# Rebalancing the on-chip rings: a fifth adjacency-tile slot, shorter rings for byte marks and returning partial sums, and a separate ring constant for the general path

A Trainium2 kernel in raw Bass, reviewed for correctness before it was run.

## The reference

~~~python
import numpy as np
import jax
import jax.numpy as jnp
def _softmax(x, axis=-1):
    return jax.nn.softmax(x, axis=axis)
def _gelu(x):
    return jax.nn.gelu(x, approximate=True)
def _silu(x):
    return jax.nn.silu(x)
def _sigmoid(x):
    return jax.nn.sigmoid(x)
def _layernorm(x, axis=-1, eps=1e-5):
    m = jnp.mean(x, axis=axis, keepdims=True)
    v = jnp.var(x, axis=axis, keepdims=True)
    return (x - m) / jnp.sqrt(v + eps)
def _scatter_add(tgt, idx, src, axis=0):
    return tgt.at[idx].add(src)
def _segment_sum(src, seg, n):
    return jax.ops.segment_sum(src, seg, n)
kernel_name = 'mk_adj_preln_d2_adj_128_b20718'
def setup_inputs(seed: int = 0):
    np.random.seed(seed)
    _w = jnp.asarray
    def _rec_inputs():
        import jax
        import jax.numpy as jnp
        _gk = jax.random.key(seed)
        x = -0.0005207 + 1.001 * jax.random.normal(jax.random.fold_in(_gk, 1), (8192, 128), jnp.float32)
        _a = jax.random.bernoulli(jax.random.fold_in(_gk, 2), 0.000488281, (8192, 8192))
        _a = jnp.logical_or(_a, jnp.swapaxes(_a, -1, -2))
        _a = jnp.logical_or(_a, jnp.eye(8192, dtype=bool))
        _af = _a.astype(jnp.float32)
        adj = _af
        return x, adj
    x, adj = _rec_inputs()
    def _L0_gnn_setup():
        import jax, jax.numpy as jnp
        import numpy as np
        N = 16384
        U = 128
        AVG_DEGREE = 32
        key = jax.random.key(seed)
        kx, ka, kw = jax.random.split(key, 3)
        x = jax.random.normal(kx, (N, U), dtype=jnp.float32)
        adj = (jax.random.uniform(ka, (N, N)) < AVG_DEGREE / N).astype(jnp.float32)
        W = jax.random.normal(kw, (U, U), dtype=jnp.float32) * 0.05
        b = jnp.zeros((U,), dtype=jnp.float32)
        return {'x': x, 'adj': adj, 'W': W, 'b': b}
    _L0_gnn_all = _L0_gnn_setup()
    _L0_gnn_in = {k: v for k, v in _L0_gnn_all.items() if k in ('W', 'b', )}
    del _L0_gnn_all
    def _L1_gnn_setup():
        import jax, jax.numpy as jnp
        import numpy as np
        N = 8192
        D_IN = 128
        D_OUT = 128
        key = jax.random.key(seed)
        k1, k2, k3, k4 = jax.random.split(key, 4)
        x = jax.random.normal(k1, (N, D_IN), dtype=jnp.float32)
        adj = jax.random.uniform(k2, (N, N), dtype=jnp.float32)
        W = jax.random.normal(k3, (D_OUT, D_IN), dtype=jnp.float32) * (1.0 / np.sqrt(D_IN))
        b = jax.random.normal(k4, (D_OUT,), dtype=jnp.float32) * 0.01
        return {'x': x, 'adj': adj, 'W': W, 'b': b}
    _L1_gnn_all = _L1_gnn_setup()
    _L1_gnn_in = {k: v for k, v in _L1_gnn_all.items() if k in ('W', 'b', )}
    del _L1_gnn_all
    return {
        "x": x,
        "adj": adj,
        "L0_gnn_W": _L0_gnn_in["W"],
        "L0_gnn_b": _L0_gnn_in["b"],
        "L1_gnn_W": _L1_gnn_in["W"],
        "L1_gnn_b": _L1_gnn_in["b"],
    }
def reference(x, adj, L0_gnn_W, L0_gnn_b, L1_gnn_W, L1_gnn_b):
    import jax
    import jax.numpy as jnp
    def _L0_gnn_ref(x, adj, W, b):
        import jax, jax.numpy as jnp
        import numpy as np
        N = 16384
        U = 128
        AVG_DEGREE = 32
        adj = jax.lax.stop_gradient(adj)
        neigh1 = adj @ x
        x1 = jax.nn.swish(neigh1 @ W + b)
        neigh2 = adj @ x1
        x2 = jax.nn.swish(neigh2 @ W + b)
        return x2
    def _L1_gnn_ref(x, adj, W, b):
        import jax, jax.numpy as jnp
        import numpy as np
        N = 8192
        D_IN = 128
        D_OUT = 128
        a_hat = adj + jnp.eye(adj.shape[0], dtype=adj.dtype)
        d_inv_sqrt = jnp.sum(a_hat, axis=1) ** (-0.5)
        a_norm = a_hat * d_inv_sqrt[:, None] * d_inv_sqrt[None, :]
        out = a_norm @ x
        out = out @ W.T + b
        return out
    h = jnp.maximum(_layernorm(x, axis=-1), 0.0)
    x = x + _L0_gnn_ref(h, adj, L0_gnn_W, L0_gnn_b)
    h = jnp.maximum(_layernorm(x, axis=-1), 0.0)
    x = x + _L1_gnn_ref(h, adj, L1_gnn_W, L1_gnn_b)
    return x
_drawn_inputs = setup_inputs
def setup_inputs(seed=0):
    import zlib
    import numpy as np
    out = dict(_drawn_inputs(seed))
    spreads = {'L0_gnn_b': (0.0, 0.1)}
    factors = {'L1_gnn_b': 25.821}
    for name, (base, spread) in spreads.items():
        noise = np.random.default_rng([zlib.crc32(name.encode()), seed]).standard_normal(out[name].shape)
        drawn = base * np.exp(spread * noise) if base else spread * noise
        out[name] = jnp.asarray(drawn.astype(out[name].dtype))
    for name, factor in factors.items():
        out[name] = (out[name] * factor).astype(out[name].dtype)
    return out
~~~

## The kernel before

This version passed the check below.

Parts that the change does not touch are left out, as marked.

~~~python
import numpy as np
import concourse.bass as bass
from concourse import mybir
from contextlib import ExitStack
F32 = mybir.dt.float32
I32 = mybir.dt.int32
ALU = mybir.AluOpType
ACT = mybir.ActivationFunctionType
AX = mybir.AxisListType
F16 = mybir.dt.float16
E4 = mybir.dt.float8e4
E5 = mybir.dt.float8e5
U8 = mybir.dt.uint8
U32 = mybir.dt.uint32
U16 = mybir.dt.uint16
P = 128
N = 8192
D = 128
NB = N // P
CW = 512
CB = CW // P
NC = N // CW
TB = 4
TC = NB // TB
RING = 4
EPS = 1e-5
MAGIC = float(0x5F3759DF)
HUGE = 3e38
UB = 2 * TB
UC = NB // UB
WORDS = CW // 4
GB = 2
GC = UC // GB
GT = GB * UB // TB
MARK_RING = 8
TILE = TB * CW
MARK = 16.0
MARK_WORD = 0x10101010
MARK_BIT = 4
ONE_LOG = 5
ONE = 2.0 ** -ONE_LOG
LO = 64.0
H_SCALE = 4096.0
BIT = {0: 3, 4: 2, 2: 1, 6: 0, 1: 7, 5: 6, 3: 5, 7: 4}
NORM_PARTS = [16, 16, 32]
H_PART = 8
SUM_BOUND = 93000.0
KEPT = 3
KEPT_AFTER = (4, 5, 5, 6, 7, 7, 8, 9, 9, 10, 11, 11)
COUNT_STEPS = 11
SUMS_OUT_AFTER = 2
PROJECT_AFTER = 4
BIAS_AFTER = 7
SIGMOID_AFTER = 8
GATE_AFTER = 10
HIGH_AFTER = 11
LOW_AFTER = 14
COUNT_FROM = 2
KEPT_UNPACK_AFTER = 4
EARLY_OUT_LAG = 2
SECOND_ORDER = (3, 0, 4, 1, 5, 2, 6, 15, 7, 14, 8, 13, 9, 12, 10, 11)
THIRD_UNITS = ((0, 1), (2, 3), (6, 7), (4, 5))
PART_SLOTS = 8
def second_pieces(n):
    if n < KEPT:
        return [((UC - 1,), False)]
    first = n - 1
    units = list(range(first // 2, UC))
    return [(tuple(units[a:a + 2]), a == 0 and first % 2 == 1) for a in range(0, len(units), 2)]
class Piece:
    def __init__(self, step, n, units, half):
        self.step, self.n, self.units, self.half = step, n, units, half
    def blocks(self):
        for g, u in enumerate(self.units):
            for k in range(TB if self.half and g == 0 else 0, UB):
                yield u * UB + k, g, k
PIECES = [Piece(k, n, units, half) for k, n in enumerate(SECOND_ORDER) for units, half in second_pieces(n)]
PIECES += [Piece(NC + n, n, units, False) for n in range(NC) for units in THIRD_UNITS]
FIRST_PIECE = [min(m for m, piece in enumerate(PIECES) if piece.step == k) for k in range(2 * NC)] + [len(PIECES)]
PART_RANK = {n: r for r, n in enumerate(n for n in SECOND_ORDER if n >= KEPT)}
def project_blocks():
    sizes = [sum(len(list(piece.blocks())) for piece in PIECES if piece.step == k) for k in range(2 * NC)]
    at = [6]
    for k in range(1, 2 * NC):
        at.append(min(max(6, PROJECT_GAP - (sizes[k - 1] - at[k - 1])), sizes[k] - 2))
    return at
PROJECT_GAP = 28
PROJECT_BLOCK = project_blocks()
MADE_AT = {n: k for k, n in enumerate(SECOND_ORDER)}
def chain(dve, step, start):
    count = [start]
    def link(ins):
        ins.then_inc(step, 1)
        count[0] = count[0] + 1
        dve.wait_ge(step, count[0])
    return link
RSQRT_STEPS = 11
SCALE_STEPS = 5 + RSQRT_STEPS
def rsqrt(nc, link, v, r, a):
    link(nc.vector.tensor_scalar(r.bitcast(I32), v.bitcast(I32), 1, None, ALU.logical_shift_right))
    link(nc.vector.tensor_scalar(r.bitcast(I32), r.bitcast(I32), -1.0, MAGIC, ALU.mult, ALU.add))
    for _ in range(3):
        link(nc.vector.scalar_tensor_tensor(a, r, -0.5, r, ALU.mult, ALU.mult))
        link(nc.vector.tensor_tensor(a, a, v, ALU.mult))
        link(nc.vector.scalar_tensor_tensor(r, a, 1.5, r, ALU.add, ALU.mult))
def norm_scales(nc, link, stats, total, var, rstd, tmp):
    st = stats.rearrange("p (j s) -> p j s", s=6)
    tot = total.rearrange("p (j s) -> p j s", s=2)
    link(nc.vector.tensor_tensor(tot, st[:, :, 1:3], st[:, :, 4:6], ALU.add))
    link(nc.vector.tensor_tensor(tmp, st[:, :, 1], st[:, :, 4], ALU.subtract))
    link(nc.vector.scalar_tensor_tensor(tmp, tmp, 0.25, tmp, ALU.mult, ALU.mult))
    link(nc.vector.scalar_tensor_tensor(var, tot[:, :, 1], 1.0 / D, tmp, ALU.mult, ALU.add))
    link(nc.vector.tensor_scalar(var, var, EPS, None, ALU.add))
    rsqrt(nc, link, var, rstd, tmp)
class GeneralSignals:
    def __init__(self, sem):
        self.x_in = [sem(f"g_x_in{q}") for q in range(4)]
        self.tile_in = [sem(f"g_tile_in{s}") for s in range(RING)]
        self.tile_mm, self.tile_red, self.degstep = sem("g_tile_mm"), sem("g_tile_red"), sem("g_degstep")
        self.degacc_done, self.own_ready = sem("g_degacc_done"), sem("g_own_ready")
        self.nT_ready, self.z_done, self.zb_ready = sem("g_nT_ready"), sem("g_z_done"), sem("g_zb_ready")
        self.sig_ready, self.node_ready, self.gated = sem("g_sig_ready"), sem("g_node_ready"), sem("g_gated")
        self.xch_in = [sem("g_xch_in0"), sem("g_xch_in1")]
        self.xn_ready = sem("g_xn_ready")
        self.xn_out = [sem("g_xn_out0"), sem("g_xn_out1")]
        self.stat_done, self.scale_step, self.rs_done = sem("g_stat_done"), sem("g_scale_step"), sem("g_rs_done")
        self.stats_ready, self.xb_ready, self.out_ready = sem("g_stats_ready"), sem("g_xb_ready"), sem("g_out_ready")
        self.out_done = [sem("g_out_done0"), sem("g_out_done1")]
        self.neigh_done, self.ln_stat, self.ln_step = sem("g_neigh_done"), sem("g_ln_stat"), sem("g_ln_step")
        self.ln_ready, self.h_ready, self.deg_done = sem("g_ln_ready"), sem("g_h_ready"), sem("g_deg_done")
        self.dcol_done, self.dinv_step = sem("g_dcol_done"), sem("g_dinv_step")
def program(nc, x, adj, w0, b0, w1t, b1, out):
    adj_t = adj.rearrange("(t p) n -> t p n", p=P)
    x_v = x.rearrange("(j p) d -> p j d", p=P)
    out_v = out.rearrange("(j p) d -> p j d", p=P)
    ctx = ExitStack()
    with ctx:
        def sb(name, shape, dt=F32):
            return ctx.enter_context(nc.sbuf_tensor(name, shape, dt))
        def pb(name):
            return ctx.enter_context(nc.psum_tensor(name, [P, CW], F32))
        def sem(name):
            return ctx.enter_context(nc.semaphore(name))
        xn_dram = nc.dram_tensor("xn_scratch", [N, D], F32, kind="Internal").ap()
        part_dram = nc.dram_tensor("part_scratch", [(NC - KEPT) * P, CW], F32, kind="Internal").ap()
# ... lines 146 to 148 left out
        node_b = sb("node_b", [P, NB * D])
        ring = sb("ring", [P, RING * TILE])
        bits = sb("bits", [P, NC * UC * WORDS], U32)
        marks = sb("marks", [P, MARK_RING * TILE], U8)
        unused = sb("unused", [P, TILE], U8)
        kept_marks = sb("kept_marks", [P, KEPT * CB * CW], U8)
# ... lines 155 to 190 left out
        degtile = xch[:, CW:2 * CW]
        acc_ps = [pb("acc0_ps"), pb("acc1_ps")]
        early_ps = pb("early_ps")
        kept_ps = [pb(f"kept{n}_ps") for n in range(KEPT)]
# ... lines 195 to 197 left out
        G = GeneralSignals(sem)
        x_in = [sem(f"x_in{u}") for u in range(len(NORM_PARTS))]
        w_in = sem("w_in")
        tile_in = [sem(f"tile_in{s}") for s in range(RING)]
        ones_set, ident_zero, ident_set, ident8_set, row_zero = (
            sem("ones_set"), sem("ident_zero"), sem("ident_set"), sem("ident8_set"), sem("row_zero"))
        ln_stat, ln_step, ln_ready = sem("ln_stat"), sem("ln_step"), sem("ln_ready")
        hy_ready, hhi_ready, h_ready = sem("hy_ready"), sem("hhi_ready"), sem("h_ready")
        marked, counted, tile_mm = sem("marked"), sem("counted"), sem("tile_mm")
        pack4_ready, pack2_ready, bits_ready = sem("pack4_ready"), sem("pack2_ready"), sem("bits_ready")
        count_step, counted16, dcol_done, deg_done = sem("count_step"), sem("counted16"), sem("dcol_done"), sem("deg_done")
# ... lines 209 to 212 left out
        zs_ready, yn_ready, hi_ready, node_ready = sem("zs_ready"), sem("yn_ready"), sem("hi_ready"), sem("node_ready")
        early_ready, part_out, part_in = sem("early_ready"), sem("part_out"), [sem(f"part_in{q}") for q in range(PART_SLOTS)]
        kept_unpacked, kept_used = sem("kept_unpacked"), sem("kept_used")
        unpacked, own_unpacked, own_added, slot_used = sem("unpacked"), sem("own_unpacked"), sem("own_added"), sem("slot_used")
# ... lines 217 to 223 left out
        settled = sem("settled")
        node_a16, node_b16 = node_a[:, :].bitcast(F16), node_b[:, :].bitcast(F16)
        bits_v = bits[:, :].rearrange("p (c u w) -> p c u w", c=NC, u=UC)
        kept_v = kept_marks[:, :].bitcast(U32).rearrange("p (n q w) -> p n q w", n=KEPT, q=CB)
        def blocks(buf, first, n):
            return buf[:, bass.ds(first * D, n * D)]
        def hi_of(node, j, n=1):
            return node[:, j * D:(j + n) * D]
        def lo_of(node, j, n=1):
            return node[:, (NB + j) * D:(NB + j + n) * D]
        def b3(ap):
            return ap.rearrange("p (j d) -> p j d", d=D)
        def bias(which):
            return b_sb[:, which * D:(which + 1) * D].unsqueeze(1).to_broadcast([P, CB, D])
        def half(buf, par):
            return buf[:, par * CW:(par + 1) * CW]
        def slot(i):
            return ring[:, (i % RING) * TILE:(i % RING + 1) * TILE]
        def mark_tile(g):
            return marks[:, (g % MARK_RING) * TILE:(g % MARK_RING + 1) * TILE]
        def part_slot(n):
            q = PART_RANK[n] % PART_SLOTS
            return parts_in[:, q * CW:(q + 1) * CW]
        def unpack_bit(dst, src, k):
            shift = ALU.logical_shift_left if BIT[k] < MARK_BIT else ALU.logical_shift_right
            return nc.vector.tensor_scalar(dst, src, abs(MARK_BIT - BIT[k]), MARK_WORD, shift, ALU.bitwise_and)
        def branch(eng, fast, general):
            eng.wait_ge(flag_ready, 1)
            found = eng.value_load(flag[0:1, 0:1], min_val=0, max_val=1)
            with eng.If(found == 0):
                fast()
            with eng.Else():
                for par in range(2):
                    eng.wait_ge(out_done[par], 16 * NC // 2)
                general()
        def chunks(eng, body):
            body(0, 0)
            with eng.Fori(1, NC // 2) as turn:
                body(turn, 1)
        block = ctx.enter_context(nc.Block())
        @block.sync
        def _(sp):
            def load_x(a, n, arrived):
                sp.dma_start(b3(node_b[:, a * D:(a + n) * D]), x_v[:, a:a + n, :]).then_inc(arrived, 16)
            def load_tile(g):
                sp.dma_start(slot(g), adj_t[g, :, :]).then_inc(tile_in[g % RING], 16)
            load_x(0, NORM_PARTS[0], x_in[0])
            load_tile(0)
            sp.dma_start(w_sb[:, 0:D], w0).then_inc(w_in, 16)
            sp.dma_start(w_sb[:, D:2 * D], w1t).then_inc(w_in, 16)
            sp.dma_start(b_sb[:, 0:D], b0.to_broadcast([P, D])).then_inc(w_in, 16)
            sp.dma_start(b_sb[:, D:2 * D], b1.to_broadcast([P, D])).then_inc(w_in, 16)
            load_x(NORM_PARTS[0], NORM_PARTS[1], x_in[1])
            load_tile(1)
            load_tile(2)
            load_x(NORM_PARTS[0] + NORM_PARTS[1], NORM_PARTS[2], x_in[2])
            load_tile(3)
            for g in range(RING, NC * TC):
                sp.wait_ge(marked, g - RING + 1)
                sp.wait_ge(counted, g - RING + 1)
                load_tile(g)
            sp.wait_ge(tile_mm, NC * TC)
            sp.wait_ge(bits_ready, NC * GC)
            for k, n in enumerate(SECOND_ORDER):
                par = k % 2
                if k >= 2:
                    sp.wait_ge(xn_ready, k - 1)
                sp.dma_start(b3(half(xch, par)), x_v[:, n * CB:(n + 1) * CB, :]).then_inc(xch_in[par], 16)
                if n >= KEPT:
                    sp.wait_ge(part_out, 16 * (n - KEPT + 1))
                    before = [k2 for k2, n2 in enumerate(SECOND_ORDER) if n2 >= KEPT and PART_RANK[n2] == PART_RANK[n] - PART_SLOTS]
                    if before:
                        sp.wait_ge(nT_ready, NC + before[0] + 1)
                    sp.dma_start(part_slot(n), part_v[n - KEPT, :, :]).then_inc(part_in[PART_RANK[n] % PART_SLOTS], 16)
            for n in range(NC):
                par = n % 2
                if n < 2:
                    sp.wait_ge(xn_ready, NC - 1 + n)
                    sp.wait_ge(xn_out[0], 16 * NC // 2)
                    sp.wait_ge(xn_out[1], 16 * NC // 2)
                else:
                    sp.wait_ge(out_ready, n - 1)
                sp.dma_start(b3(half(xch, par)), xn_v[:, n * CB:(n + 1) * CB, :]).then_inc(xch_in[par], 16)
            def general():
                for q in range(4):
                    load_x(q * 16, 16, G.x_in[q])
                for p in range(3):
                    def body(turn, least):
                        first = least == 0
                        for par in range(2):
                            c = turn * 2 + par
                            for i in range(TC):
                                g = c * TC + i + NC * TC * p
                                if not (p == 0 and first and par == 0 and i < RING):
                                    sp.wait_ge(G.tile_mm, g - RING + 1)
                                    if p == 0 or (p == 1 and first and par == 0 and i < RING):
                                        sp.wait_ge(G.tile_red, g - RING + 1)
                                sp.dma_start(slot(i), adj_t[bass.ds(c * TC + i, 1), :, :].rearrange("o p n -> p (o n)")
                                             ).then_inc(G.tile_in[i % RING], 16)
                    chunks(sp, body)
            branch(sp, lambda: sp.wait_ge(flag_ready, 1), general)
        @block.gpsimd
        def _(pool):
            nc.gpsimd.memset(ident[:, :], 0.0).then_inc(ident_zero, 1)
            pool.wait_ge(ident_zero, 1)
            nc.gpsimd.affine_select(out=ident[:, :], in_=ident[:, :], compare_op=ALU.not_equal, fill=1.0, base=0,
                                    pattern=[[-1, P]], channel_multiplier=1).then_inc(ident_set, 1)
            for part in range(NB // H_PART):
                pool.wait_ge(hy_ready, part + 1)
                nc.gpsimd.tensor_scalar(hi_of(node_a16, part * H_PART, H_PART), blocks(node_b, part * H_PART, H_PART),
                                        1.0, 1.0, ALU.mult, ALU.mult).then_inc(hhi_ready, 1)
            for k, n in enumerate(SECOND_ORDER):
                pool.wait_ge(hi2_ready, k + 1)
                nc.gpsimd.tensor_tensor(lo_of(node_a16, n * CB, CB), y[:, :], hi_of(node_a16, n * CB, CB),
                                        ALU.subtract).then_inc(node2_ready, 1)
            def general():
                def body(turn, least):
# ... lines 341 to 348 left out
            branch(pool, lambda: pool.wait_ge(flag_ready, 1), general)
        @block.tensor
        def _(pe):
            def settle():
                pe.sem_inc(settled, 1)
            def project(t, w):
# ... lines 355 to 360 left out
                for b in range(CB):
                    o = (t % 2) * CW + b * P
                    last = nc.tensor.matmul(z_ps[:, b * D:(b + 1) * D], nT[:, o:o + P], w, start=True, stop=True)
                last.then_inc(z_done, 1)
            def degree_columns(t):
# ... lines 366 to 368 left out
                for b in range(CB):
                    last = nc.tensor.matmul(deg_ps[:, b:b + 1], count16[:, b * P:(b + 1) * P], ones16[:, :], start=True, stop=True)
                last.then_inc(dcol_done, 1)
            def early(c, i, m):
                into = kept_ps[2] if c == 2 else early_ps
                for q in range(TB):
                    j = i * TB + q
                    byte = m[:, q * CW:(q + 1) * CW]
                    nc.tensor.matmul(into[:, :], hi_of(node_b16, j), byte.bitcast(E4), start=(j == 0), stop=False)
                    last = nc.tensor.matmul(into[:, :], lo_of(node_b16, j), byte.bitcast(E5), start=False,
                                            stop=(c > 2 and j == (c - 1) * CB - 1))
                return last
            def kept_block(c, n, q):
                j = (c - 2) * CB + q
                byte = kept_marks[:, (n * CB + q) * CW:(n * CB + q + 1) * CW]
                nc.tensor.matmul(kept_ps[n][:, :], hi_of(node_b16, j), byte.bitcast(E4), start=(j == 0), stop=False)
                return nc.tensor.matmul(kept_ps[n][:, :], lo_of(node_b16, j), byte.bitcast(E5), start=False, stop=False)
            pe.wait_ge(ones_set, 3)
            pe.wait_ge(w_in, 64)
            for c in range(NC):
# ... lines 389 to 391 left out
                for i in range(TC):
# ... lines 393 to 403 left out
                    if c >= 2 and i <= c - 2:
# ... lines 405 to 410 left out
                        last = early(c, i, m)
                    last.then_inc(tile_mm, 1)
                    if c == 0 and i == 12:
                        pe.wait_ge(wsq_ready, 1)
                        nc.tensor.matmul(wsum_ps, ones[:, :], wsq, start=True, stop=True).then_inc(wsum_done, 1)
                    if c == 1 and i == 7:
                        pe.wait_ge(s_ready, 1)
                        nc.tensor.matmul(scol_ps, s_row[:, :], first_row[:, :], start=True, stop=True).then_inc(s_col_done, 1)
                    if c >= 1 and i == PROJECT_AFTER:
                        project(c - 1, w_sb[:, 0:D])
# ... lines 421 to 431 left out
            for m, piece in enumerate(PIECES):
# ... lines 433 to 435 left out
                first_of_step, last_of_step = m == FIRST_PIECE[k], m + 1 == FIRST_PIECE[k + 1]
                into = kept_ps[n] if second and n < KEPT else acc_ps[k % 2]
                node, low = (node_b16, E5) if second else (node_a16, E4)
                if k == NC + 6 and first_of_step:
                    pe.wait_ge(differ_ready, 1)
                    nc.tensor.matmul(differ_ps, ones[:, :], flag_f[:, :], start=True, stop=True).then_inc(differ_sum, 1)
                pe.wait_ge(unpacked, m + 1)
                if first_of_step and k >= 2:
# ... lines 444 to 448 left out
                for at, (j, g, k8) in enumerate(piece_blocks):
# ... lines 450 to 455 left out
                    o = (g * UB + k8) * CW
                    byte = slot(m).bitcast(U8)[:, o:o + CW]
                    opens = first_of_step and at == 0 and not (second and n < KEPT)
                    closes = last_of_step and at == len(piece_blocks) - 1
                    nc.tensor.matmul(into[:, :], hi_of(node, j), byte.bitcast(E4), start=opens, stop=False)
                    last = nc.tensor.matmul(into[:, :], lo_of(node, j), byte.bitcast(low), start=False, stop=closes)
                    if of_step == PROJECT_BLOCK[k]:
                        project(NC + k - 1, w_sb[:, 0:D] if k <= NC else w_sb[:, D:2 * D])
# ... lines 464 to 470 left out
            def general():
                def g_project(t, par, p, first):
                    pe.wait_ge(G.nT_ready, t + 1)
                    if not (first and p == 0):
                        pe.wait_ge(G.zb_ready, t)
                    w = w_sb[:, 0:D] if p < 2 else w_sb[:, D:2 * D]
                    for b in range(CB):
                        last = nc.tensor.matmul(z_ps[:, b * D:(b + 1) * D], nT[:, par * CW + b * P:par * CW + (b + 1) * P], w,
                                                start=True, stop=True)
                    last.then_inc(G.z_done, 1)
                    if p == 0:
                        pe.wait_ge(G.degacc_done, t + 1)
                        if not first:
                            pe.wait_ge(G.deg_done, t)
                        for b in range(CB):
                            last = nc.tensor.matmul(deg_ps[:, b:b + 1], degacc[:, par * CW + b * P:par * CW + (b + 1) * P],
                                                    ones[:, 0:1], start=True, stop=True)
                        last.then_inc(G.dcol_done, 1)
                for p in range(3):
                    h = node_b if p == 1 else node_a
                    def body(turn, least):
                        first = least == 0
                        for par in range(2):
                            c = turn * 2 + par
                            t = c + NC * p
                            for i in range(TC):
                                pe.wait_ge(G.tile_in[i % RING], 16 * (t * (TC // RING) + i // RING + 1))
                                if p == 0 and first and par == 0 and i % 4 == 0:
                                    pe.wait_ge(G.h_ready, i // 4 + 1)
                                if p > 0 and first and par == 0:
                                    pe.wait_ge(G.node_ready, NC * (p - 1) + i + 1)
                                for q in range(TB):
                                    j = i * TB + q
                                    last = nc.tensor.matmul(acc_ps[par][:, :], h[:, j * D:(j + 1) * D], slot(i)[:, q * CW:(q + 1) * CW],
                                                            start=(j == 0), stop=(j == NB - 1 and p < 2))
                                last.then_inc(G.tile_mm, 1)
                                if i == 1 and not (first and par == 0 and p == 0):
                                    g_project(t - 1, 1 - par, p - 1 if first and par == 0 else p, first and p == 0 and par == 1)
                            if p == 2:
                                pe.wait_ge(G.own_ready, c + 1)
                                for b in range(CB):
                                    o = par * CW + b * D
                                    last = nc.tensor.matmul(acc_ps[par][:, b * P:(b + 1) * P], own[:, o:o + D], ident[:, :],
                                                            start=False, stop=(b == CB - 1))
                                last.then_inc(G.neigh_done, 1)
                    chunks(pe, body)
                g_project(3 * NC - 1, 1, 2, False)
            branch(pe, lambda: pe.wait_ge(flag_ready, 1), general)
        @block.scalar
        def _(act):
            def make_h(part):
                first = part * H_PART
# ... lines 523 to 527 left out
            def sums_out(t):
                act.wait_ge(tile_mm, (t + 1) * TC)
                if t >= 2:
                    act.wait_ge(z_done, t - 1)
                nc.scalar.mul(half(nT, t % 2), acc_ps[t % 2][:, :], 1 / (ONE * H_SCALE)).then_inc(nT_ready, 1)
            def early_out(c):
                act.wait_ge(tile_mm, c * TC + c - 1)
                if c == KEPT:
                    act.wait_ge(alpha_ready, 1)
# ... lines 537 to 547 left out
            for c in range(NC):
                for i in range(TC):
# ... lines 550 to 553 left out
                    if c == 0 and i % 2 == 0 and 4 <= i < NB // H_PART * 2:
                        make_h(i // 2)
                    act.wait_ge(tile_in[g % RING], 16 * (g // RING + 1))
                    if g > 0:
                        act.wait_ge(counted, g)
                    nc.scalar.activation(unused[:, :], slot(g).bitcast(U32), ACT.Sign,
                                         accum_out=nz_count[:, g:g + 1]).then_inc(counted, 1)
                    if c >= 1 and i == SUMS_OUT_AFTER:
# ... lines 562 to 593 left out
            for n in range(NC):
                act.wait_ge(slot_used, FIRST_PIECE[NC + n + 1])
                act.wait_ge(z_done, 2 * NC + n - 1)
                nc.scalar.mul(half(nT, n % 2), acc_ps[n % 2][:, :], 1 / (ONE * H_SCALE)).then_inc(nT_ready, 1)
                if n > 0:
                    store_out(n - 1)
# ... lines 600 to 603 left out
            def general():
# ... lines 605 to 610 left out
                for p in range(3):
                    def body(turn, least):
                        first = least == 0
                        for par in range(2):
# ... lines 615 to 625 left out
                            if p > 0:
                                src = x_v if p == 1 else xn_v
                                act.dma_start(b3(half(xch, par)), src[:, bass.ds(c * CB, CB), :]).then_inc(G.xch_in[par], 16)
                            if p == 2:
                                act.wait_ge(G.neigh_done, c + 1)
                            else:
                                act.wait_ge(G.tile_mm, TC * (t + 1))
                            nc.scalar.copy(half(nT, par), acc_ps[par][:, :]).then_inc(G.nT_ready, 1)
                            if p < 2:
                                act.wait_ge(G.zb_ready, t + 1)
                                nc.scalar.activation(sig[:, :], zb[:, :], ACT.Sigmoid).then_inc(G.sig_ready, 1)
                            if p == 1:
# ... lines 638 to 643 left out
                                act.wait_ge(G.xn_ready, c + 1)
                                act.dma_start(xn_v[:, bass.ds(c * CB, CB), :], b3(half(xnew, par))).then_inc(G.xn_out[par], 16)
                            if p == 2:
                                act.wait_ge(G.out_ready, c + 1)
                                act.dma_start(out_v[:, bass.ds(c * CB, CB), :], b3(half(xnew, par))).then_inc(G.out_done[par], 16)
                    chunks(act, body)
                for par in range(2):
# ... lines 651 to 653 left out
        def _(dve):
# ... lines 655 to 673 left out
            def mark(g):
                dve.wait_ge(tile_in[g % RING], 16 * (g // RING + 1))
                if g >= MARK_RING:
                    dve.wait_ge(tile_mm, g - MARK_RING + 1)
                nc.vector.tensor_scalar(mark_tile(g), slot(g), 1.0, MARK, ALU.is_equal, ALU.mult).then_inc(marked, 1)
            def pack_half(r):
                first = (r * GT % MARK_RING) * TILE
# ... lines 681 to 827 left out
            def unpack(m):
                piece = PIECES[m]
                if m >= RING:
                    dve.wait_ge(slot_used, m - RING + 1)
                to = slot(m).bitcast(U32).rearrange("p (g k w) -> p g k w", g=GB, k=UB)
                a, n = piece.units[0], len(piece.units)
# ... lines 834 to 850 left out
            def sums_in(k):
# ... lines 852 to 855 left out
                else:
                    dve.wait_ge(part_in[PART_RANK[n] % PART_SLOTS], 16 * (PART_RANK[n] // PART_SLOTS + 1))
                    nc.vector.scalar_tensor_tensor(half(nT, par), acc_ps[par][:, :], alpha[:, 0:1], part_slot(n),
                                                   ALU.mult, ALU.add).then_inc(nT_ready, 1)
# ... lines 860 to 913 left out
            dve.wait_ge(bits_ready, NC * GC)
            for m in range(RING - 1):
                unpack(m)
            for step in range(COUNT_STEPS):
# ... lines 918 to 922 left out
            gate(NC - 1)
            unpack(RING - 1)
            low_part(NC - 1)
            made = RING
            for k in range(2 * NC):
                if k == 0:
# ... lines 929 to 933 left out
                else:
                    finish_third(k - 1 - NC)
                while made < min(len(PIECES), FIRST_PIECE[k + 1] + RING - 1):
                    if made == FIRST_PIECE[NC]:
                        dve.wait_ge(ident8_set, 1)
# ... lines 939 to 945 left out
                    compare_counts()
                if k == NC + 8:
                    dve.wait_ge(differ_sum, 1)
                    nc.vector.tensor_scalar(flag[:, :], differ_ps, 0.0, None, ALU.is_gt).then_inc(flag_ready, 1)
            finish_third(NC - 1)
            def general():
                for q in range(4):
                    norm((G.ln_stat, G.ln_step, G.ln_ready), G.x_in[q], q, q * 16, 16, 1.0)
                for p in range(3):
                    def body(turn, least):
                        first = least == 0
                        for par in range(2):
                            c = turn * 2 + par
                            t = c + NC * p
                            if p == 0:
                                acc = half(degacc, par)
                                for i in range(TC):
                                    g = c * TC + i
                                    dve.wait_ge(G.tile_in[i % RING], 16 * (c * (TC // RING) + i // RING + 1))
                                    if i == 0 and not first:
                                        dve.wait_ge(G.dcol_done, c - 1)
                                    til = slot(i).rearrange("p (q n) -> p n q", q=TB)
                                    nc.vector.tensor_reduce(acc if i == 0 else degtile, til, AX.X, ALU.add).then_inc(G.tile_red, 1)
                                    dve.wait_ge(G.tile_red, g + 1)
                                    if i > 0:
                                        last = nc.vector.tensor_tensor(acc, acc, degtile, ALU.add)
                                        last.then_inc(G.degacc_done if i == TC - 1 else G.degstep, 1)
                                        if i < TC - 1:
                                            dve.wait_ge(G.degstep, c * (TC - 2) + i)
                                dve.wait_ge(G.z_done, c + 1)
                                nc.vector.tensor_tensor(b3(zb[:, :]), b3(z_ps[:, :]), bias(0), ALU.add).then_inc(G.zb_ready, 1)
                                dve.wait_ge(G.dcol_done, c + 1)
                                nc.vector.tensor_scalar(deg[:, bass.ds(c * CB, CB)], deg_ps, 1.0, None, ALU.add).then_inc(G.deg_done, 1)
                                dve.wait_ge(G.sig_ready, c + 1)
                                nc.vector.tensor_tensor(blocks(node_b, c * CB, CB), zb[:, :], sig[:, :], ALU.mult).then_inc(G.node_ready, 1)
                                continue
                            zb3, z3, x_c, xn = b3(zb[:, :]), b3(z_ps[:, :]), half(xch, par), half(xnew, par)
                            dve.wait_ge(G.z_done, t + 1)
                            if p == 1:
                                nc.vector.tensor_tensor(zb3, z3, bias(0), ALU.add).then_inc(G.zb_ready, 1)
# ... lines 986 to 988 left out
                                dve.wait_ge(G.xch_in[par], 16 * turn + 16)
                                if not first:
                                    dve.wait_ge(G.xn_out[par], 16 * turn)
                                nc.vector.tensor_tensor(xn, x_c, zb[:, :], ALU.add).then_inc(G.xn_ready, 1)
# ... lines 993 to 996 left out
                                dve.wait_ge(G.stat_done, c + 1)
                                if not (first and par == 0):
                                    dve.wait_ge(G.node_ready, t)
                                norm_scales(nc, chain(dve, G.scale_step, c * SCALE_STEPS), stats[:, 0:6 * CB], mv[:, 0:2 * CB],
                                            var[:, 0:CB], rstd[:, 0:CB], tmp[:, 0:CB])
                                nc.vector.scalar_tensor_tensor(rstd[:, 0:CB], rstd[:, 0:CB], 1.0, dinv[:, bass.ds(c * CB, CB)],
                                                               ALU.mult, ALU.mult).then_inc(G.rs_done, 1)
                                dve.wait_ge(G.rs_done, c + 1)
# ... lines 1005 to 1007 left out
                            else:
                                dd = dinv[:, bass.ds(c * CB, CB)].unsqueeze(2).to_broadcast([P, CB, D])
                                nc.vector.tensor_tensor(zb3, z3, dd, ALU.mult).then_inc(G.zb_ready, 1)
                                dve.wait_ge(G.zb_ready, t + 1)
# ... lines 1012 to 1031 left out
def kernel(x, adj, L0_gnn_W, L0_gnn_b, L1_gnn_W, L1_gnn_b):
    import concourse.bacc as bacc
    from concourse.bass_utils import run_bass_kernel_spmd
    nc = bacc.Bacc("TRN2", target_bir_lowering=False, num_devices=1, dynamic_dma_scratch_size=1024)
    tiles = np.asarray(adj).reshape(NC, CW, TC, TB, P).transpose(0, 2, 4, 3, 1)
    arrays = {
        "x": np.ascontiguousarray(x),
# ... lines 1039 to 1044 left out
    args = [nc.dram_tensor(k, a.shape, mybir.dt.from_np(a.dtype), kind="ExternalInput").ap() for k, a in arrays.items()]
    out = nc.dram_tensor("out", (N, D), F32, kind="ExternalOutput").ap()
# ... lines 1047 to 1050 left out
~~~

## The change

The change deepens the ring that holds incoming adjacency tiles, and later the unpacked mark pieces, from four slots to five. This gives the DMA stream and the unpacking more room to run ahead. The space comes from halving the byte-mark ring to four tiles and the partial-sum slots to four. The general path keeps a four-slot ring through `G_RING` and `g_slot`, because its loops count `TC // G_RING` whole rounds per chunk.

~~~diff
--- before.py
+++ after.py
@@ -21,9 +21,10 @@
 CB = CW // P
 NC = N // CW
 TB = 4
 TC = NB // TB
-RING = 4
+RING = 5
+G_RING = 4
 EPS = 1e-5
 MAGIC = float(0x5F3759DF)
 HUGE = 3e38
 UB = 2 * TB
@@ -31,9 +32,9 @@
 WORDS = CW // 4
 GB = 2
 GC = UC // GB
 GT = GB * UB // TB
-MARK_RING = 8
+MARK_RING = 4
 TILE = TB * CW
 MARK = 16.0
 MARK_WORD = 0x10101010
 MARK_BIT = 4
@@ -59,9 +60,9 @@
 KEPT_UNPACK_AFTER = 4
 EARLY_OUT_LAG = 2
 SECOND_ORDER = (3, 0, 4, 1, 5, 2, 6, 15, 7, 14, 8, 13, 9, 12, 10, 11)
 THIRD_UNITS = ((0, 1), (2, 3), (6, 7), (4, 5))
-PART_SLOTS = 8
+PART_SLOTS = 4
 def second_pieces(n):
     if n < KEPT:
         return [((UC - 1,), False)]
     first = n - 1
@@ -114,9 +115,9 @@
     rsqrt(nc, link, var, rstd, tmp)
 class GeneralSignals:
     def __init__(self, sem):
         self.x_in = [sem(f"g_x_in{q}") for q in range(4)]
-        self.tile_in = [sem(f"g_tile_in{s}") for s in range(RING)]
+        self.tile_in = [sem(f"g_tile_in{s}") for s in range(G_RING)]
         self.tile_mm, self.tile_red, self.degstep = sem("g_tile_mm"), sem("g_tile_red"), sem("g_degstep")
         self.degacc_done, self.own_ready = sem("g_degacc_done"), sem("g_own_ready")
         self.nT_ready, self.z_done, self.zb_ready = sem("g_nT_ready"), sem("g_z_done"), sem("g_zb_ready")
         self.sig_ready, self.node_ready, self.gated = sem("g_sig_ready"), sem("g_node_ready"), sem("g_gated")
@@ -238,8 +239,10 @@
         def half(buf, par):
             return buf[:, par * CW:(par + 1) * CW]
         def slot(i):
             return ring[:, (i % RING) * TILE:(i % RING + 1) * TILE]
+        def g_slot(i):
+            return slot(i % G_RING)
         def mark_tile(g):
             return marks[:, (g % MARK_RING) * TILE:(g % MARK_RING + 1) * TILE]
         def part_slot(n):
             q = PART_RANK[n] % PART_SLOTS
@@ -277,8 +280,9 @@
             load_tile(1)
             load_tile(2)
             load_x(NORM_PARTS[0] + NORM_PARTS[1], NORM_PARTS[2], x_in[2])
             load_tile(3)
+            load_tile(4)
             for g in range(RING, NC * TC):
                 sp.wait_ge(marked, g - RING + 1)
                 sp.wait_ge(counted, g - RING + 1)
                 load_tile(g)
@@ -313,14 +317,14 @@
                         for par in range(2):
                             c = turn * 2 + par
                             for i in range(TC):
                                 g = c * TC + i + NC * TC * p
-                                if not (p == 0 and first and par == 0 and i < RING):
-                                    sp.wait_ge(G.tile_mm, g - RING + 1)
-                                    if p == 0 or (p == 1 and first and par == 0 and i < RING):
-                                        sp.wait_ge(G.tile_red, g - RING + 1)
-                                sp.dma_start(slot(i), adj_t[bass.ds(c * TC + i, 1), :, :].rearrange("o p n -> p (o n)")
-                                             ).then_inc(G.tile_in[i % RING], 16)
+                                if not (p == 0 and first and par == 0 and i < G_RING):
+                                    sp.wait_ge(G.tile_mm, g - G_RING + 1)
+                                    if p == 0 or (p == 1 and first and par == 0 and i < G_RING):
+                                        sp.wait_ge(G.tile_red, g - G_RING + 1)
+                                sp.dma_start(g_slot(i), adj_t[bass.ds(c * TC + i, 1), :, :].rearrange("o p n -> p (o n)")
+                                             ).then_inc(G.tile_in[i % G_RING], 16)
                     chunks(sp, body)
             branch(sp, lambda: sp.wait_ge(flag_ready, 1), general)
         @block.gpsimd
         def _(pool):
@@ -493,16 +497,16 @@
                         for par in range(2):
                             c = turn * 2 + par
                             t = c + NC * p
                             for i in range(TC):
-                                pe.wait_ge(G.tile_in[i % RING], 16 * (t * (TC // RING) + i // RING + 1))
+                                pe.wait_ge(G.tile_in[i % G_RING], 16 * (t * (TC // G_RING) + i // G_RING + 1))
                                 if p == 0 and first and par == 0 and i % 4 == 0:
                                     pe.wait_ge(G.h_ready, i // 4 + 1)
                                 if p > 0 and first and par == 0:
                                     pe.wait_ge(G.node_ready, NC * (p - 1) + i + 1)
                                 for q in range(TB):
                                     j = i * TB + q
-                                    last = nc.tensor.matmul(acc_ps[par][:, :], h[:, j * D:(j + 1) * D], slot(i)[:, q * CW:(q + 1) * CW],
+                                    last = nc.tensor.matmul(acc_ps[par][:, :], h[:, j * D:(j + 1) * D], g_slot(i)[:, q * CW:(q + 1) * CW],
                                                             start=(j == 0), stop=(j == NB - 1 and p < 2))
                                 last.then_inc(G.tile_mm, 1)
                                 if i == 1 and not (first and par == 0 and p == 0):
                                     g_project(t - 1, 1 - par, p - 1 if first and par == 0 else p, first and p == 0 and par == 1)
@@ -960,12 +964,12 @@
                             if p == 0:
                                 acc = half(degacc, par)
                                 for i in range(TC):
                                     g = c * TC + i
-                                    dve.wait_ge(G.tile_in[i % RING], 16 * (c * (TC // RING) + i // RING + 1))
+                                    dve.wait_ge(G.tile_in[i % G_RING], 16 * (c * (TC // G_RING) + i // G_RING + 1))
                                     if i == 0 and not first:
                                         dve.wait_ge(G.dcol_done, c - 1)
-                                    til = slot(i).rearrange("p (q n) -> p n q", q=TB)
+                                    til = g_slot(i).rearrange("p (q n) -> p n q", q=TB)
                                     nc.vector.tensor_reduce(acc if i == 0 else degtile, til, AX.X, ALU.add).then_inc(G.tile_red, 1)
                                     dve.wait_ge(G.tile_red, g + 1)
                                     if i > 0:
                                         last = nc.vector.tensor_tensor(acc, acc, degtile, ALU.add)
~~~

## The check

The check is the build for the chip, then a run in the instruction-level simulator with its race detector on. The run must end, and the outputs must be finite and agree with the reference within bounds. The ways it can end:

A. it passes
B. a data race: two accesses to the same memory (SBUF, PSUM or DRAM) that nothing orders, a PSUM bank conflict among them
C. a semaphore race: a wait that different increments can meet, or an increment or clear that is not ordered with a wait and can change what the wait sees
D. deadlock or hang: instructions wait on each other for ever, whether the build finds the cycle, the simulator stops, or the run times out
E. NaN or inf turns up in an output or on the way
F. wrong values: finite, but they differ from the reference by more than the check allows
G. a read of memory that was never written or still holds another tile's data, or an access out of bounds
H. the build refuses the kernel: no space, an operand or instruction that the hardware rules do not allow, or a check of the builder such as low-precision accumulation
I. the chip stops the program with an error

## The review, before the run

**Space.** A ring slot is 2048 fp32, or 8 KiB per partition, so `ring` grows from 32 to 40 KiB. `marks` shrinks from 16 to 8 KiB. `parts_in` needs 4·512·4 B = 8 KiB instead of 16. Both old sizes and both new sizes agree, so `parts_in` may be a view of `marks`; its allocation is not shown. Even then the total is unchanged. Semaphores: `tile_in` gains one and `part_in` loses four.

**Tile ring, first pass.** `load_tile(4)` fills the new slot. The loop starts at g = 5 and waits for `marked` and `counted` at g − 4. Those counts mean tile g − 5, the slot's last owner, has been read by both DVE and ACT. Readers wait for `16 * (g // RING + 1)` on `tile_in[g % RING]`, which holds for any ring size. Only one load per semaphore is in flight. Safe.

**Handover to unpacking.** 256 is not a multiple of 5, so tile 255 now sits in slot 0 and tile 254 in slot 4. The first `unpack(0)` therefore overwrites the tile that ACT counts last; before, that tile was in slot 3. A full wait on `counted` covers this. A wait of one less would not. That wait is not shown.

**Unpack ring.** `unpack(m)` waits for `slot_used` ≥ m − RING + 1. `range(RING - 1)` makes pieces 0–3, `unpack(RING - 1)` makes piece 4 with no wait, and `made = RING` follows. In step k the largest m is `FIRST_PIECE[k+1] + RING - 2`. It needs `slot_used` ≥ `FIRST_PIECE[k+1] - 1`, the same for any RING. PE now has four pieces past the current step ready instead of three, so its mid-step projection has more slack. No cycle found.

**Partial slots.** There are 13 ranks in four slots. Rank 4 (n = 15, k = 7) waits for `nT_ready` ≥ 16 + 0 + 1. SP has already waited for `xn_ready` ≥ 6, so step 0 is long consumed. Rank 12 (k = 15) depends on rank 8 (k = 11) and SP already holds `xn_ready` ≥ 14. The DVE wait `16 * (rank // PART_SLOTS + 1)` matches the loads per slot. If the slots alias `marks`, SP's waits on `tile_mm` = 256 and `bits_ready` = 64 come before the first part load.

**Mark ring against PE.** `mark(g)` waits for `tile_mm` ≥ g − 3, so PE has read tile g − 4. DVE can now lead PE by four tiles, not eight. PE's wait on `wsq_ready` comes after tile 12 and leaves `tile_mm` = 13, so DVE may reach g = 16. The wait on `s_ready` leaves 24, so DVE may reach 27, which is i = 11 of chunk 1. Kept unpacking at i = 4 and bias at i = 7 fall inside the lead. The low halves of h in chunk 0 must appear less than four tiles after PE needs them; their place is not shown.

**Mark ring against packing.** This deserves the least trust. `GT` = 4, so `first = (r * GT % MARK_RING) * TILE` is now always 0, and every group occupies the whole ring. `pack_half(r)` must read before `mark(4r+4)` writes slot 0, and `tile_mm` speaks only for PE. If `pack_half` follows mark 4r+3, engine order protects the read, or a `pack4_ready` wait does. If it follows mark 4r+4, as the old double buffer allowed, it reads the next group's bytes and races with that write. A back-to-back read then overwrite on DVE with no semaphore is a smaller worry. ACT's own wait on `counted` before rewriting `unused` suggests that same-engine rewrites get ordered explicitly here. The call site is not shown; the most natural place is directly after the fourth mark.

**General path.** All shown loads, waits and reads use `G_RING` and `g_slot`. 16 is a multiple of 4, so the counts hold. The 0/1 adjacency should not take this branch.

**Numerics and PSUM.** No arithmetic, dtype or bank assignment changes.

Chances: A 0.50, B 0.27, C 0.02, D 0.09, E 0.01, F 0.04, G 0.02, H 0.04, I 0.01

Forecast: A

## The result

The version failed with a data race.

~~~text
RaceCondition: Single-core race (core 0)
WRITE(marks) without proper synchronization with prior op READ(marks) which is DVE instruction #129, but this WRITE is only synchronized with DVE instructions through #127.
Prior Instruction I-12787 : DVE TensorScalarPtr wait:S[marked]>=4 out=[dt.uint32@xnew_set:[[1024, 128], [1, 1024]]] in=[dt.uint32@marks_set:[[2048, 128], [1024, 2], [1, 512]], 1, dt.uint32@marks_set+512:[[2048, 128], [1024, 2], [1, 512]]] op0=AluOpType.logical_shift_left reverse0=False op1=AluOpType.bitwise_or reverse1=False apply_transpose=False is_tensor_scalar_addr=False is_scalar_tensor_tensor=True is_tensor_tensor_scan=False negate_second_output=False  update:S[pack4_ready]++1
Current Instruction I-12790 : DVE TensorScalarPtr wait:S[tile_mm]>=1 out=[dt.uint8@marks_set:[[8192, 128], [1, 2048]]] in=[dt.float32@ring_set+8192:[[10240, 128], [1, 2048]], 1, 16] op0=AluOpType.is_equal reverse0=False op1=AluOpType.mult reverse1=False apply_transpose=False is_tensor_scalar_addr=False is_scalar_tensor_tensor=False is_tensor_tensor_scan=False negate_second_output=False  update:S[marked]++1
~~~

## The repair

A later version passed the same check. Against the failing version:

~~~diff
--- before.py
+++ after.py
@@ -673,18 +673,19 @@
                 norm((ln_stat, ln_step, ln_ready), x_in[part], part, sum(NORM_PARTS[:part]), NORM_PARTS[part], H_SCALE)
             def h_low(part):
                 dve.wait_ge(hhi_ready, part + 1)
                 nc.vector.tensor_tensor(lo_of(node_a16, part * H_PART, H_PART), blocks(node_b, part * H_PART, H_PART),
                                         hi_of(node_a16, part * H_PART, H_PART), ALU.subtract).then_inc(h_ready, 1)
             def mark(g):
                 dve.wait_ge(tile_in[g % RING], 16 * (g // RING + 1))
                 if g >= MARK_RING:
                     dve.wait_ge(tile_mm, g - MARK_RING + 1)
+                    dve.wait_ge(pack4_ready, (g - MARK_RING) // GT + 1)
                 nc.vector.tensor_scalar(mark_tile(g), slot(g), 1.0, MARK, ALU.is_equal, ALU.mult).then_inc(marked, 1)
             def pack_half(r):
                 first = (r * GT % MARK_RING) * TILE
                 m = marks[:, first:first + GT * TILE].bitcast(U32).rearrange("p (g h w) -> p g h w", g=GB, h=2)
                 dve.wait_ge(marked, (r + 1) * GT)
                 nc.vector.scalar_tensor_tensor(pack4.rearrange("p (g w) -> p g w", g=GB), m[:, :, 0, :], 1, m[:, :, 1, :],
                                                ALU.logical_shift_left, ALU.bitwise_or).then_inc(pack4_ready, 1)
             def pack_again(r):
                 dve.wait_ge(pack4_ready, r + 1)
~~~

## Why

**The fault.** The cause is `MARK_RING = 4` together with the body of `mark`, which did not change. `GT` is 4, so `first = (r * GT % MARK_RING) * TILE` is 0 for every r, and each `pack_half(r)` reads the whole mark ring. The next tile's `mark` overwrites part of what was just read.

**The two instructions.** The prior one waits for `S[marked]>=4`, which is `(r + 1) * GT` with r = 0, so it is `pack_half(0)`. Its two inputs start at words 0 and 512, in two groups 1024 words apart. Together they cover 2048 words, or 8192 bytes, per partition: mark tiles 0 to 3.

The current one waits for `S[tile_mm]>=1`, which is `g - MARK_RING + 1` with g = 4. It reads `ring_set+8192`, ring slot 4, and writes 2048 bytes from offset 0 of `marks_set`. It is `mark(4)`, writing over mark tile 0.

**What orders them.** Both run on DVE, and the read is issued first. Before its write, `mark(4)` waits only for `tile_in[4]` and `tile_mm`.
- `load_tile(4)` is issued up front by SP and says nothing about DVE.
- `tile_mm` counts PE's tiles. It shows that PE has read mark tile 0, not that the pack has.

The signal that the pack itself raises when it finishes is `pack4_ready`, and `mark` does not wait for it. The detector does not take issue order between these two DVE instructions as completion. It credits the write with DVE instructions through #127, and the pack is #129. The pack's own wait for `marked` ≥ 4 proves that `mark(3)` finished, but nothing after that wait covers the pack itself.

**Why the version before passed.** With eight tiles, groups alternated between the two halves of the ring. `mark(4)` to `mark(7)` wrote the half that `pack_half(0)` had not read. Tile 0 was next written by `mark(8)`. By then DVE could have met `pack_again(0)`'s wait for `pack4_ready` ≥ 1, or `pack_half(1)`'s wait for `marked` ≥ 8, which a later DVE instruction satisfies. Which of these closed it is not settled, since the call sites are left out.

**The repair.** The added line is the whole diff:

`dve.wait_ge(pack4_ready, (g - MARK_RING) // GT + 1)`

For g = 4 to 7 it asks for 1, so `pack_half(0)` has finished. For g = 8 it asks for 2. For the last tile, g = 255, it asks for 63, so `pack_half(62)` has finished.

This is a cure, because the wait is met by the completion of the very instruction that reads the bytes. It cannot block for ever as long as `pack_half(r)` is issued before `mark(4r + 4)`. The message shows that order for r = 0, and the passing run implies it for the rest. Only the wait at the first tile of each group carries new information; at the next three it repeats the same value.

**Unrelated lines.** The repaired version keeps `RING = 5`, `G_RING`, `g_slot`, `PART_SLOTS = 4` and `load_tile(4)`, and it passes. Restoring `MARK_RING = 8` alone would also be expected to remove the race, if the space allows (not run).

**Not settled.** Which DVE instructions #127 and #128 are cannot be read from the lines printed.

## On a chip

Harm on a chip looks unlikely, because the reader is ahead of the writer in one engine's queue and the Trainium skill's page "VectorE: DVE Perf Modes" says that the next Vector op does not start until the pipe has drained. That page also says an op that is not held starts earlier, and its rule gives no reason to hold this write as far as the two printed instructions show, since all their operands start at partition 0. Its measured stale data concern a read after a write, not a write after a read. So nothing shown proves the order safe, and no run on a chip is shown.

## The review in hindsight

The review went to the right place: "Mark ring against packing. This deserves the least trust", with `first` always 0 and every group filling the ring. It then closed the case that occurred with "engine order protects the read". That assumed that issue order on DVE counts as completion, and it was not checked.

The shown code argues against it. `chain` makes DVE wait on its own increment after every link, and the general path waits for `G.tile_red` straight after the reduce that raises it. (`pack_half`'s wait for DVE's own `marked` is the same habit, but it is printed only with the result and the repair.) The review saw the same habit in ACT's wait on `counted` and still called the back-to-back overwrite "a smaller worry".

The body of `mark` was a changed-meaning site: with four tiles its only guard on reuse, `tile_mm`, names one of two readers. Setting PE and the pack side by side, and asking which wait covers the pack, gives no answer in the lines shown. The call sites are left out, so a wait placed there could not be excluded. But of the review's two call-order cases, the first passes the detector only with a wait or an explicit drain that covers the pack, and the review called it safe without one. That made the forecast A, with B at 0.27.

## What to carry to other kernels

When a ring is shortened, list every reader of a slot and find the wait or explicit drain that proves each one finished before the next write; a wait that names one engine's reader does not by itself cover a reader on another engine. Count this again when the ring becomes exactly as long as the group a reader takes, because the slack that the other half gave is gone. A read followed by a later instruction's overwrite on DVE also needs a wait or an explicit drain that covers the read under this detector: issue order did not count as completion in the run above.
